# First full DLRM tower kernel: gathers, pairwise dots and three dense layers, pipelined over blocks of 512 samples

A Trainium2 kernel in raw Bass, reviewed for correctness before it was run.

## The reference

~~~python
import numpy as np
import jax
import jax.numpy as jnp
def _softmax(x, axis=-1):
    return jax.nn.softmax(x, axis=axis)
def _gelu(x):
    return jax.nn.gelu(x, approximate=True)
def _silu(x):
    return jax.nn.silu(x)
def _sigmoid(x):
    return jax.nn.sigmoid(x)
def _layernorm(x, axis=-1, eps=1e-05):
    m = jnp.mean(x, axis=axis, keepdims=True)
    v = jnp.var(x, axis=axis, keepdims=True)
    return (x - m) / jnp.sqrt(v + eps)
def _scatter_add(tgt, idx, src, axis=0):
    return tgt.at[idx].add(src)
def _segment_sum(src, seg, n):
    return jax.ops.segment_sum(src, seg, n)
kernel_name = 'mk_dlrm_tower_d1_rec_r8_786a94'
def setup_inputs(seed: int=0):
    np.random.seed(seed)
    _w = jnp.asarray
    def _rec_inputs():
        import jax
        import jax.numpy as jnp
        _tk = jax.random.key(seed)
        dense_ctx = jax.random.normal(jax.random.fold_in(_tk, 190), (2048, 16), jnp.float32)
        ids = jnp.stack([jax.random.randint(jax.random.fold_in(_tk, 200 + f), (2048,), 0, v, jnp.int32) for f, v in enumerate([12500, 12500, 125000, 12500, 1000, 1250, 1250, 12500, 1250, 12500, 1250, 1250, 12500, 1000, 1250, 12500, 1250, 12500, 1000, 1000, 1250, 1000, 1000, 1000, 1250, 1250, 1250])], axis=1)
        tbl_0 = 0.05 * jax.random.normal(jax.random.fold_in(_tk, 500 + 0), (12500, 128), jnp.float32)
        tbl_1 = 0.05 * jax.random.normal(jax.random.fold_in(_tk, 500 + 1), (12500, 128), jnp.float32)
        tbl_2 = 0.05 * jax.random.normal(jax.random.fold_in(_tk, 500 + 2), (125000, 128), jnp.float32)
        tbl_3 = 0.05 * jax.random.normal(jax.random.fold_in(_tk, 500 + 3), (12500, 128), jnp.float32)
        tbl_4 = 0.05 * jax.random.normal(jax.random.fold_in(_tk, 500 + 4), (1000, 128), jnp.float32)
        tbl_5 = 0.05 * jax.random.normal(jax.random.fold_in(_tk, 500 + 5), (1250, 128), jnp.float32)
        tbl_6 = 0.05 * jax.random.normal(jax.random.fold_in(_tk, 500 + 6), (1250, 128), jnp.float32)
        tbl_7 = 0.05 * jax.random.normal(jax.random.fold_in(_tk, 500 + 7), (12500, 128), jnp.float32)
        tbl_8 = 0.05 * jax.random.normal(jax.random.fold_in(_tk, 500 + 8), (1250, 128), jnp.float32)
        tbl_9 = 0.05 * jax.random.normal(jax.random.fold_in(_tk, 500 + 9), (12500, 128), jnp.float32)
        tbl_10 = 0.05 * jax.random.normal(jax.random.fold_in(_tk, 500 + 10), (1250, 128), jnp.float32)
        tbl_11 = 0.05 * jax.random.normal(jax.random.fold_in(_tk, 500 + 11), (1250, 128), jnp.float32)
        tbl_12 = 0.05 * jax.random.normal(jax.random.fold_in(_tk, 500 + 12), (12500, 128), jnp.float32)
        tbl_13 = 0.05 * jax.random.normal(jax.random.fold_in(_tk, 500 + 13), (1000, 128), jnp.float32)
        tbl_14 = 0.05 * jax.random.normal(jax.random.fold_in(_tk, 500 + 14), (1250, 128), jnp.float32)
        tbl_15 = 0.05 * jax.random.normal(jax.random.fold_in(_tk, 500 + 15), (12500, 128), jnp.float32)
        tbl_16 = 0.05 * jax.random.normal(jax.random.fold_in(_tk, 500 + 16), (1250, 128), jnp.float32)
        tbl_17 = 0.05 * jax.random.normal(jax.random.fold_in(_tk, 500 + 17), (12500, 128), jnp.float32)
        tbl_18 = 0.05 * jax.random.normal(jax.random.fold_in(_tk, 500 + 18), (1000, 128), jnp.float32)
        tbl_19 = 0.05 * jax.random.normal(jax.random.fold_in(_tk, 500 + 19), (1000, 128), jnp.float32)
        tbl_20 = 0.05 * jax.random.normal(jax.random.fold_in(_tk, 500 + 20), (1250, 128), jnp.float32)
        tbl_21 = 0.05 * jax.random.normal(jax.random.fold_in(_tk, 500 + 21), (1000, 128), jnp.float32)
        tbl_22 = 0.05 * jax.random.normal(jax.random.fold_in(_tk, 500 + 22), (1000, 128), jnp.float32)
        tbl_23 = 0.05 * jax.random.normal(jax.random.fold_in(_tk, 500 + 23), (1000, 128), jnp.float32)
        tbl_24 = 0.05 * jax.random.normal(jax.random.fold_in(_tk, 500 + 24), (1250, 128), jnp.float32)
        tbl_25 = 0.05 * jax.random.normal(jax.random.fold_in(_tk, 500 + 25), (1250, 128), jnp.float32)
        tbl_26 = 0.05 * jax.random.normal(jax.random.fold_in(_tk, 500 + 26), (1250, 128), jnp.float32)
        _rk = jax.random.fold_in(_tk, 7)
        W_top1 = 0.0521996 * jax.random.normal(jax.random.fold_in(_tk, 801), (367, 512), jnp.float32)
        W_top2 = 0.0441942 * jax.random.normal(jax.random.fold_in(_tk, 802), (512, 256), jnp.float32)
        W_top3 = 0.0625 * jax.random.normal(jax.random.fold_in(_tk, 803), (256, 1), jnp.float32)
        b_top1 = jnp.zeros((512,), jnp.float32)
        b_top2 = jnp.zeros((256,), jnp.float32)
        return (dense_ctx, ids, tbl_0, tbl_1, tbl_2, tbl_3, tbl_4, tbl_5, tbl_6, tbl_7, tbl_8, tbl_9, tbl_10, tbl_11, tbl_12, tbl_13, tbl_14, tbl_15, tbl_16, tbl_17, tbl_18, tbl_19, tbl_20, tbl_21, tbl_22, tbl_23, tbl_24, tbl_25, tbl_26, W_top1, b_top1, W_top2, b_top2, W_top3)
    dense_ctx, ids, tbl_0, tbl_1, tbl_2, tbl_3, tbl_4, tbl_5, tbl_6, tbl_7, tbl_8, tbl_9, tbl_10, tbl_11, tbl_12, tbl_13, tbl_14, tbl_15, tbl_16, tbl_17, tbl_18, tbl_19, tbl_20, tbl_21, tbl_22, tbl_23, tbl_24, tbl_25, tbl_26, W_top1, b_top1, W_top2, b_top2, W_top3 = _rec_inputs()
    def _L0_rec_setup():
        import jax, jax.numpy as jnp
        import numpy as np
        def _tri_indices(num_feas):
            return np.array([i * num_feas + j for j in range(1, num_feas) for i in range(j)], dtype=np.int32)
        key = jax.random.key(seed)
        batch, num_feas, embed_dim = (2048, 27, 128)
        inputs = jax.random.normal(key, (batch, num_feas, embed_dim), dtype=jnp.float32)
        return {'inputs': inputs, 'num_feas': num_feas}
    _L0_rec_all = _L0_rec_setup()
    _L0_rec_in = {k: v for k, v in _L0_rec_all.items() if k in ()}
    del _L0_rec_all
    return {'dense_ctx': dense_ctx, 'ids': ids, 'tbl_0': tbl_0, 'tbl_1': tbl_1, 'tbl_2': tbl_2, 'tbl_3': tbl_3, 'tbl_4': tbl_4, 'tbl_5': tbl_5, 'tbl_6': tbl_6, 'tbl_7': tbl_7, 'tbl_8': tbl_8, 'tbl_9': tbl_9, 'tbl_10': tbl_10, 'tbl_11': tbl_11, 'tbl_12': tbl_12, 'tbl_13': tbl_13, 'tbl_14': tbl_14, 'tbl_15': tbl_15, 'tbl_16': tbl_16, 'tbl_17': tbl_17, 'tbl_18': tbl_18, 'tbl_19': tbl_19, 'tbl_20': tbl_20, 'tbl_21': tbl_21, 'tbl_22': tbl_22, 'tbl_23': tbl_23, 'tbl_24': tbl_24, 'tbl_25': tbl_25, 'tbl_26': tbl_26, 'W_top1': W_top1, 'b_top1': b_top1, 'W_top2': W_top2, 'b_top2': b_top2, 'W_top3': W_top3}
def reference(dense_ctx, ids, tbl_0, tbl_1, tbl_2, tbl_3, tbl_4, tbl_5, tbl_6, tbl_7, tbl_8, tbl_9, tbl_10, tbl_11, tbl_12, tbl_13, tbl_14, tbl_15, tbl_16, tbl_17, tbl_18, tbl_19, tbl_20, tbl_21, tbl_22, tbl_23, tbl_24, tbl_25, tbl_26, W_top1, b_top1, W_top2, b_top2, W_top3):
    import jax
    import jax.numpy as jnp
    def _L0_rec_ref(inputs, num_feas):
        import jax, jax.numpy as jnp
        import numpy as np
        def _tri_indices(num_feas):
            return np.array([i * num_feas + j for j in range(1, num_feas) for i in range(j)], dtype=np.int32)
        dot = jnp.einsum('bnd,bmd->bnm', inputs, inputs)
        idx = jnp.asarray(_tri_indices(num_feas))
        flat = dot.reshape(inputs.shape[0], num_feas * num_feas)
        return flat[:, idx]
    e = jnp.stack([tbl_0[ids[:, 0]], tbl_1[ids[:, 1]], tbl_2[ids[:, 2]], tbl_3[ids[:, 3]], tbl_4[ids[:, 4]], tbl_5[ids[:, 5]], tbl_6[ids[:, 6]], tbl_7[ids[:, 7]], tbl_8[ids[:, 8]], tbl_9[ids[:, 9]], tbl_10[ids[:, 10]], tbl_11[ids[:, 11]], tbl_12[ids[:, 12]], tbl_13[ids[:, 13]], tbl_14[ids[:, 14]], tbl_15[ids[:, 15]], tbl_16[ids[:, 16]], tbl_17[ids[:, 17]], tbl_18[ids[:, 18]], tbl_19[ids[:, 19]], tbl_20[ids[:, 20]], tbl_21[ids[:, 21]], tbl_22[ids[:, 22]], tbl_23[ids[:, 23]], tbl_24[ids[:, 24]], tbl_25[ids[:, 25]], tbl_26[ids[:, 26]]], axis=1)
    z = _L0_rec_ref(e, 27)
    z = z.reshape(z.shape[0], -1)
    h = jnp.concatenate([z, dense_ctx], axis=1)
    h = jnp.maximum(h @ W_top1 + b_top1, 0.0)
    h = jnp.maximum(h @ W_top2 + b_top2, 0.0)
    y = h @ W_top3
    return y
_drawn_inputs = setup_inputs
def setup_inputs(seed=0):
    import zlib
    import numpy as np
    out = dict(_drawn_inputs(seed))
    spreads = {'b_top1': (0.0, 0.1), 'b_top2': (0.0, 0.1)}
    factors = {}
    for name, (base, spread) in spreads.items():
        noise = np.random.default_rng([zlib.crc32(name.encode()), seed]).standard_normal(out[name].shape)
        drawn = base * np.exp(spread * noise) if base else spread * noise
        out[name] = jnp.asarray(drawn.astype(out[name].dtype))
    for name, factor in factors.items():
        out[name] = (out[name] * factor).astype(out[name].dtype)
    return out
~~~

## The kernel

A first version; none has passed the check yet.

The kernel gathers 27 embedding rows per sample and transposes them so that the embedding dimension lies on the partitions. It forms the Gram matrices of four samples per matmul, keeping only the diagonal sample blocks. It packs the strict triangle with the dense features into `flat`, transposes that, and runs the 367-512-256-1 tower with samples on the free dimension. Each engine peels block 0 and loops over the remaining blocks, and the late stages of block s-1 are interleaved with the gathers, transposes and dots of block s under hand-written semaphores.

~~~python
from contextlib import ExitStack
import concourse.bass as bass
from concourse import mybir
P = 128
F32 = mybir.dt.float32
I32 = mybir.dt.int32
ALU = mybir.AluOpType
ACT = mybir.ActivationFunctionType
def dlrm_tower(nc, dense, ids, tables, w1, b1, w2, b2, w3, y):
    B, FEATS = ids.shape
    D = tables[0].shape[1]
    DENSE = dense.shape[1]
    H1, H2 = w2.shape
    FLAT = w1.shape[0]
    PAIRS = FEATS * (FEATS - 1) // 2
    assert D == P and FLAT == PAIRS + DENSE
    TILE = P
    TT = 4
    BLOCK = TILE * TT
    BLOCKS = B // BLOCK
    ROWS = 32
    J = P // ROWS
    G = BLOCK // J
    GT = TILE // J
    N = FEATS - 1
    PER_BANK = 4
    QUADS = -(-FEATS // PER_BANK)
    UNIT = 2 * PER_BANK
    UNITS = GT // UNIT
    ZB = -(-N // PER_BANK)
    KC = -(-FLAT // P)
    C1 = H1 // P
    C2 = H2 // P
    def quad(q):
        return range(q * PER_BANK, min(FEATS, (q + 1) * PER_BANK))
    ctx = ExitStack()
    with ctx:
        def sb(name, shape, dt=F32):
            return ctx.enter_context(nc.sbuf_tensor(name, shape, dt))
        def ps(name, shape):
            return ctx.enter_context(nc.psum_tensor(name, shape, F32))
        def sem(name):
            return ctx.enter_context(nc.semaphore(name))
        idx = sb("idx", [P, TT, FEATS], I32)
        emb = sb("emb", [P, 2, FEATS, D])
        embT = sb("embT", [P, 2, TILE, ROWS])
        gram = sb("gram", [P, N, G])
        flat = sb("flat", [P, J, FLAT])
        flatT = sb("flatT", [P, KC, BLOCK])
        h1T = sb("h1T", [P, C1, BLOCK])
        h2T = sb("h2T", [P, C2, BLOCK])
        y_sb = sb("y_sb", [1, 2, BLOCK])
        w1_sb = sb("w1_sb", [P, KC, H1])
        w2_sb = sb("w2_sb", [P, C1, H2])
        w3_sb = sb("w3_sb", [P, C2])
        b1_sb = sb("b1_sb", [P, C1])
        b2_sb = sb("b2_sb", [P, C2])
        ident = sb("ident", [P, P])
        turn_ps = [ps(f"turn_ps{i}", [P, 512]) for i in range(2)]
        gram_ps = [ps(f"gram_ps{i}", [P, 2, 512]) for i in range(2)]
        late_ps = [ps(f"late_ps{i}", [P, 512]) for i in range(2)]
        ident_zeroed = sem("ident_zeroed")
        ident_ready = sem("ident_ready")
        pad_zeroed = sem("pad_zeroed")
        weights_loaded = sem("weights_loaded")
        idx_loaded = [sem(f"idx_loaded{t}") for t in range(TT)]
        gathered = [[sem(f"gathered{b}_{q}") for q in range(QUADS)] for b in range(2)]
        gather_allowed = sem("gather_allowed")
        turned = sem("turned")
        embT_ready = sem("embT_ready")
        dotted = sem("dotted")
        gram_ready = sem("gram_ready")
        z_turned = sem("z_turned")
        flat_ready = sem("flat_ready")
        dense_loaded = sem("dense_loaded")
        flat_turned = sem("flat_turned")
        flatT_ready = sem("flatT_ready")
        h1_summed = sem("h1_summed")
        h1_ready = sem("h1_ready")
        h2_summed = sem("h2_summed")
        h2_ready = sem("h2_ready")
        y_summed = sem("y_summed")
        y_ready = sem("y_ready")
        y_stored = [sem(f"y_stored{i}") for i in range(2)]
        block = ctx.enter_context(nc.Block())
        def each_block(eng, body):
            body(0)
            with eng.Fori(1, BLOCKS) as s:
                body(s)
        def first(s):
            return isinstance(s, int) and s == 0
        @block.sync
        def _(sp):
            for t in range(TT):
                sp.dma_start(idx[:, t, :], ids[t * TILE:(t + 1) * TILE, :]).then_inc(idx_loaded[t], 16)
            for k in range(KC):
                rows = min(P, FLAT - k * P)
                sp.dma_start(w1_sb[0:rows, k, :], w1[k * P:k * P + rows, :]).then_inc(weights_loaded, 16)
            sp.dma_start(w2_sb[:, :, :], w2.rearrange("(k p) n -> p k n", p=P)).then_inc(weights_loaded, 16)
            sp.dma_start(w3_sb[:, :], w3).then_inc(weights_loaded, 16)
            sp.dma_start(b1_sb[:, :], b1).then_inc(weights_loaded, 16)
            sp.dma_start(b2_sb[:, :], b2).then_inc(weights_loaded, 16)
            def load_dense(s):
                src = dense[bass.ds(s * BLOCK, BLOCK), :].rearrange("(g j) f -> g j f", j=J)
                sp.dma_start(flat[:, :, PAIRS:FLAT], src).then_inc(dense_loaded, 16)
            load_dense(0)
            with sp.Fori(1, BLOCKS) as s:
                for t in range(TT):
                    sp.wait_ge(turned, QUADS * (TT * (s - 1) + t + 1))
                    sp.dma_start(idx[:, t, :], ids[bass.ds(s * BLOCK + t * TILE, TILE), :]).then_inc(idx_loaded[t], 16)
                sp.wait_ge(flat_turned, KC * s)
                load_dense(s)
        @block.gpsimd
        def _(pool):
            pool.memset(ident[:, :], 0.0).then_inc(ident_zeroed, 1)
            pool.wait_ge(ident_zeroed, 1)
            pool.affine_select(out=ident[:, :], in_=ident[:, :], compare_op=ALU.not_equal, fill=1.0, base=0,
                               pattern=[[-1, P]], channel_multiplier=1).then_inc(ident_ready, 1)
            def gathers(s):
                for t in range(TT):
                    pool.wait_ge(idx_loaded[t], 16 * (s + 1))
                    for q in range(QUADS):
                        if not (first(s) and t < 2):
                            pool.wait_ge(turned, QUADS * (TT * s + t - 2) + q + 1)
                        pool.sem_inc(gather_allowed, 1)
                        for f in quad(q):
                            pool.indirect_dma_start(
                                emb[:, t % 2, f, :], None, tables[f][:, :],
                                bass.IndirectOffsetOnAxis(ap=idx[:, t, f:f + 1], axis=0),
                            ).then_inc(gathered[t % 2][q], 16)
            each_block(pool, gathers)
        @block.tensor
        def _(pe):
            pe.wait_ge(ident_ready, 1)
            pe.wait_ge(weights_loaded, 16 * (KC + 4))
            pe.wait_ge(pad_zeroed, 2)
            def turn(s, t):
                for q in range(QUADS):
                    k = t * QUADS + q
                    pe.wait_ge(gathered[t % 2][q], 16 * len(quad(q)) * (2 * s + t // 2 + 1))
                    if not (first(s) and k < 2):
                        pe.wait_ge(embT_ready, QUADS * TT * s + k - 1)
                    for i, f in enumerate(quad(q)):
                        last = pe.transpose(turn_ps[k % 2][:, i * P:(i + 1) * P], emb[:, t % 2, f, :], ident[:, :])
                    last.then_inc(turned, 1)
            def dots(s, t):
                pe.wait_ge(embT_ready, QUADS * (TT * s + t + 1))
                for u in range(UNITS):
                    if not (first(s) and t == 0 and u < 2):
                        pe.wait_ge(gram_ready, UNITS * (TT * s + t) + u - 1)
                    for i in range(UNIT):
                        c = (u * UNIT + i) * J
                        o = gram_ps[u % 2][:, i // PER_BANK, (i % PER_BANK) * J * N:(i % PER_BANK + 1) * J * N]
                        last = pe.matmul(o, embT[:, t % 2, c:c + J, :], embT[:, t % 2, c:c + J, 1:FEATS],
                                         start=True, stop=True)
                    last.then_inc(dotted, 1)
            def turn_dots(s):
                pe.wait_ge(gram_ready, UNITS * TT * (s + 1))
                if not first(s):
                    pe.wait_ge(y_ready, s)
                for z in range(ZB):
                    if z >= 2:
                        pe.wait_ge(flat_ready, ZB * s + z - 1)
                    for i, n in enumerate(range(z * PER_BANK, min(N, (z + 1) * PER_BANK))):
                        last = pe.transpose(late_ps[z % 2][:, i * P:(i + 1) * P], gram[:, n, :], ident[:, :])
                    last.then_inc(z_turned, 1)
            def turn_flat(s):
                pe.wait_ge(flat_ready, ZB * (s + 1))
                pe.wait_ge(dense_loaded, 16 * (s + 1))
                for k in range(KC):
                    rows = min(P, FLAT - k * P)
                    if k >= 2:
                        pe.wait_ge(flatT_ready, KC * s + k - 1)
                    for j in range(J):
                        last = pe.transpose(late_ps[(ZB + k) % 2][0:rows, j * P:(j + 1) * P],
                                            flat[:, j, k * P:k * P + rows], ident[:, :])
                    last.then_inc(flat_turned, 1)
            def layer1(s):
                pe.wait_ge(flatT_ready, KC * (s + 1))
                for c in range(C1):
                    if c >= 2:
                        pe.wait_ge(h1_ready, C1 * s + c - 1)
                    for k in range(KC):
                        rows = min(P, FLAT - k * P)
                        last = pe.matmul(late_ps[(ZB + KC + c) % 2][:, :], w1_sb[0:rows, k, c * P:(c + 1) * P],
                                         flatT[0:rows, k, :], start=(k == 0), stop=(k == KC - 1))
                    last.then_inc(h1_summed, 1)
            def layer2(s):
                pe.wait_ge(h1_ready, C1 * (s + 1))
                for c in range(C2):
                    for k in range(C1):
                        last = pe.matmul(late_ps[(ZB + KC + C1 + c) % 2][:, :], w2_sb[:, k, c * P:(c + 1) * P],
                                         h1T[:, k, :], start=(k == 0), stop=(k == C1 - 1))
                    last.then_inc(h2_summed, 1)
            def layer3(s):
                pe.wait_ge(h2_ready, C2 * (s + 1))
                for k in range(C2):
                    last = pe.matmul(late_ps[(ZB + KC + C1 + C2) % 2][0:1, :], w3_sb[:, k:k + 1], h2T[:, k, :],
                                     start=(k == 0), stop=(k == C2 - 1))
                last.then_inc(y_summed, 1)
            def body(s):
                turn(s, 0)
                if not first(s):
                    turn_dots(s - 1)
                dots(s, 0)
                turn(s, 1)
                if not first(s):
                    turn_flat(s - 1)
                    layer1(s - 1)
                dots(s, 1)
                turn(s, 2)
                if not first(s):
                    layer2(s - 1)
                dots(s, 2)
                turn(s, 3)
                if not first(s):
                    layer3(s - 1)
                dots(s, 3)
            each_block(pe, body)
            turn_dots(BLOCKS - 1)
            turn_flat(BLOCKS - 1)
            layer1(BLOCKS - 1)
            layer2(BLOCKS - 1)
            layer3(BLOCKS - 1)
        @block.vector
        def _(dve):
            for b in range(2):
                dve.memset(embT[:, b, :, FEATS:ROWS], 0.0).then_inc(pad_zeroed, 1)
            def copy_turned(s, t):
                if not (first(s) and t < 2):
                    dve.wait_ge(dotted, UNITS * (TT * s + t - 1))
                for q in range(QUADS):
                    k = t * QUADS + q
                    n = len(quad(q))
                    dve.wait_ge(turned, QUADS * TT * s + k + 1)
                    dve.tensor_copy(
                        embT[:, t % 2, :, q * PER_BANK:q * PER_BANK + n].rearrange("p c f -> p f c"),
                        turn_ps[k % 2][:, 0:n * P].rearrange("p (f c) -> p f c", f=n),
                    ).then_inc(embT_ready, 1)
            def copy_dots(s):
                if not first(s):
                    dve.wait_ge(flat_turned, KC * s)
                for z in range(ZB):
                    dve.wait_ge(z_turned, ZB * s + z + 1)
                    for i, n in enumerate(range(z * PER_BANK + 1, min(N, (z + 1) * PER_BANK) + 1)):
                        at = n * (n - 1) // 2
                        last = dve.tensor_copy(
                            flat[:, :, at:at + n],
                            late_ps[z % 2][:, i * P:(i + 1) * P].rearrange("p (j m) -> p j m", j=J)[:, :, 0:n])
                    last.then_inc(flat_ready, 1)
            def body(s):
                copy_turned(s, 0)
                if not first(s):
                    copy_dots(s - 1)
                for t in range(1, TT):
                    copy_turned(s, t)
            each_block(dve, body)
            copy_dots(BLOCKS - 1)
        @block.scalar
        def _(act):
            def copy_gram(s, t):
                if t == 0 and not first(s):
                    act.wait_ge(z_turned, ZB * s)
                for u in range(UNITS):
                    act.wait_ge(dotted, UNITS * (TT * s + t) + u + 1)
                    g = t * GT + u * UNIT
                    for j in range(J):
                        rows = slice(j * ROWS, (j + 1) * ROWS)
                        src = gram_ps[u % 2][rows, :, 0:PER_BANK * J * N].rearrange(
                            "p b (g j n) -> p b g j n", g=PER_BANK, j=J)[:, :, :, j, :]
                        dst = gram[rows, :, g:g + UNIT].rearrange("p n (b g) -> p b g n", b=2)
                        last = act.copy(dst, src)
                    last.then_inc(gram_ready, 1)
            def copy_flat(s):
                for k in range(KC):
                    rows = min(P, FLAT - k * P)
                    act.wait_ge(flat_turned, KC * s + k + 1)
                    act.copy(flatT[0:rows, k, :], late_ps[(ZB + k) % 2][0:rows, :]).then_inc(flatT_ready, 1)
            def relu1(s):
                for c in range(C1):
                    act.wait_ge(h1_summed, C1 * s + c + 1)
                    act.activation(h1T[:, c, :], late_ps[(ZB + KC + c) % 2][:, :], ACT.Relu,
                                   bias=b1_sb[:, c:c + 1]).then_inc(h1_ready, 1)
            def relu2(s):
                for c in range(C2):
                    act.wait_ge(h2_summed, C2 * s + c + 1)
                    act.activation(h2T[:, c, :], late_ps[(ZB + KC + C1 + c) % 2][:, :], ACT.Relu,
                                   bias=b2_sb[:, c:c + 1]).then_inc(h2_ready, 1)
            def store(s, slot):
                act.wait_ge(y_summed, s + 1)
                act.copy(y_sb[0:1, slot, :].rearrange("a (g j) -> a j g", j=J),
                         late_ps[(ZB + KC + C1 + C2) % 2][0:1, :].rearrange("a (j g) -> a j g", j=J),
                         ).then_inc(y_ready, 1)
                act.wait_ge(y_ready, s + 1)
                act.dma_start(y[bass.ds(s * BLOCK, BLOCK), :].rearrange("n a -> a n"),
                              y_sb[0:1, slot, :]).then_inc(y_stored[slot], 16)
            def body(s):
                copy_gram(s, 0)
                if not first(s):
                    copy_flat(s - 1)
                    relu1(s - 1)
                copy_gram(s, 1)
                if not first(s):
                    relu2(s - 1)
                copy_gram(s, 2)
                if not first(s):
                    if not isinstance(s, int):
                        act.wait_ge(y_stored[0], 16 * (s - 1))
                    store(s - 1, 0)
                copy_gram(s, 3)
            act.wait_ge(weights_loaded, 16 * (KC + 4))
            each_block(act, body)
            copy_flat(BLOCKS - 1)
            relu1(BLOCKS - 1)
            relu2(BLOCKS - 1)
            store(BLOCKS - 1, 1)
            act.wait_ge(y_stored[0], 16 * (BLOCKS - 1))
            act.wait_ge(y_stored[1], 16)
def kernel(**inputs):
    import numpy as np
    import concourse.bacc as bacc
    from concourse.bass_utils import run_bass_kernel_spmd
    arrays = {name: np.ascontiguousarray(a) for name, a in inputs.items()}
    for name in ("b_top1", "b_top2", "W_top3"):
        arrays[name] = np.ascontiguousarray(arrays[name].reshape(-1, P).T)
    nc = bacc.Bacc("TRN2", target_bir_lowering=False, num_devices=1)
    ap = {name: nc.dram_tensor(f"in_{name}", a.shape, mybir.dt.from_np(a.dtype), kind="ExternalInput").ap()
          for name, a in arrays.items()}
    feats = arrays["ids"].shape[1]
    y = nc.dram_tensor("out_y", (arrays["ids"].shape[0], 1), F32, kind="ExternalOutput").ap()
    dlrm_tower(nc, ap["dense_ctx"], ap["ids"], [ap[f"tbl_{f}"] for f in range(feats)], ap["W_top1"], ap["b_top1"],
               ap["W_top2"], ap["b_top2"], ap["W_top3"], y)
    r = run_bass_kernel_spmd(nc, [{f"in_{name}": a for name, a in arrays.items()}], core_ids=[0])
    return r.results[0]["out_y"]
~~~

## The check

The check is the build for the chip, then a run in the instruction-level simulator with its race detector on. The run must end, and the outputs must be finite and agree with the reference within bounds. The ways it can end:

A. it passes
B. a data race: two accesses to the same memory (SBUF, PSUM or DRAM) that nothing orders, a PSUM bank conflict among them
C. a semaphore race: a wait that different increments can meet, or an increment or clear that is not ordered with a wait and can change what the wait sees
D. deadlock or hang: instructions wait on each other for ever, whether the build finds the cycle, the simulator stops, or the run times out
E. NaN or inf turns up in an output or on the way
F. wrong values: finite, but they differ from the reference by more than the check allows
G. a read of memory that was never written or still holds another tile's data, or an access out of bounds
H. the build refuses the kernel: no space, an operand or instruction that the hardware rules do not allow, or a check of the builder such as low-precision accumulation
I. the chip stops the program with an error

## The review, before the run

Constants: 4 blocks of 4 tiles, QUADS=7, UNITS=4, ZB=7, KC=3, C1=4, C2=2.

**Space.** SBUF use is about 113 KiB per partition. PSUM is 2 + 4 + 2 = 8 banks, exactly full. Each tensor is a whole number of banks, and a Gram bank uses 4·104 = 416 of 512 columns.

**Gather and `emb`.** Tile T, quad q waits for `turned` ≥ 7(T-2)+q+1, the reads of the same slot two tiles earlier. PE waits for `16 * len(quad(q)) * (2 * s + t // 2 + 1)`, always the sum of a whole group. The next group on that semaphore starts only after PE has passed this wait, so no partial sum can satisfy it. The last quad has three gathers, and `len` covers that. `gather_allowed` is never waited on and is harmless.

**`idx`.** SP reloads a tile's slice after all 7 of its quads are turned, hence after its gathers completed.

**`turn_ps`.** A block has 28 quads, an even number, so bank parity survives the block boundary. PE waits for `embT_ready` ≥ K-1, the copy of quad K-2.

**`embT`.** DVE waits for `dotted` ≥ 4(T-1), so tile T-2 is consumed. PE waits for 7(T+1) copies. Pad columns 27..31 are zeroed and PE waits for both memsets.

**`gram_ps` and `gram`.** PE waits for `gram_ready` ≥ U-1 and ACT for `dotted` ≥ U+1. ACT overwrites `gram` only after `z_turned` ≥ 7s. `turn_dots` waits for all 16 units of its block. Only the last of the four ACT copies increments, which suffices on an in-order engine.

**`late_ps`, used by five stages: the place of least trust.**
- Dots transposes alternate banks 0 and 1, gated by `flat_ready` ≥ 7s+z-1.
- Flat transposes use banks 1, 0, 1 after all seven dots copies.
- Layer 1 uses 0, 1, 0, 1 after all of `flatT_ready`, then `h1_ready` ≥ 4s+c-1.
- Layer 2 uses 0, 1 after all of `h1_ready`.
- Layer 3 uses 0 after both `h2_ready`.
- The next dots transposes wait for `y_ready` ≥ s, so bank 0 is free. Bank 1 was released before layer 3.

No two engines meet in one bank.

**`flat`.** `copy_dots` and the dense load both wait for `flat_turned` ≥ 3s. They may overlap in time, but columns 0..350 and 351..366 are disjoint bytes.

**`flatT`, `h1T`, `h2T`.** Each rewrite follows a semaphore raised by PE after its last read of the old contents.

**`y_sb`.** Blocks 0..2 use slot 0 with waits of 0, 16 and 32 on `y_stored[0]`. Block 3 uses slot 1. The final waits are 48 and 16. The store's DMA waits for `y_ready`.

**Deadlock.** In body(s), PE runs turn 0, dots transposes, dots 0, turn 1, flat transposes and layer 1, dots 1, and so on. DVE and ACT hold the matching work in compatible order. SP's `flat_turned` wait needs only tiles 0 and 1 of block s, whose indices it has already issued. The tail's dense load needs `flat_turned` ≥ 9, raised inside body(3). No cycle remains.

**Layout.** Sample = 4g+j throughout. `at = n * (n - 1) // 2` with m<n matches the reference's triangle order. The store turns (j g) back into (g j). The host reshape of biases and `W_top3` matches `[p, c]`.

**Unwritten reads and PSUM bits.** Every column read is written. Several `start=True` matmuls share a Gram bank, but none accumulates. The Trainium skill's PSUM page says the start flag clears bits, not data. Layer sums have one open group per bank.

**Build.** The ACT copy has three free dimensions and starts at partitions 0, 32, 64 or 96. The dots matmul takes 3-D stationary and moving operands against a flat output of 104 columns. Register-valued waits are numerous. These depend on the builder and cannot be fully closed from the code.

**Numerics.** Everything is fp32 with short sums.

Chances: A 66%, B 8%, C 5%, D 4%, E 1%, F 3%, G 2%, H 10%, I 1%.

Forecast: A

## The result

The version passed the check.

## Why

The version passed: it built, the simulated run ended, the race detector reported nothing, and the values agreed. No earlier try and no run with a part left out is shown. The account below is therefore read from the code, and every slip named in it is marked "not run".

**Gathers on shared semaphores.** Up to four gathers raise one `gathered[t % 2][q]`. PE waits for the sum of the whole group, `16 * len(quad(q)) * (2 * s + t // 2 + 1)`. The next group on that semaphore sits behind `pool.wait_ge(turned, QUADS * (TT * s + t - 2) + q + 1)`, which PE raises only after passing its own wait. Increments of two groups therefore never mix.

The last quad has three features, and `len(quad(q))` gives 48. With a fixed 4 (not run), PE in `turn(0, 0)`, q = 6, would wait for 64. Pool reaches the next gathers on that semaphore at t = 2, q = 6, behind `turned` ≥ 7. `turned` stops at 6, so the two would wait for ever.

**`late_ps`, two banks for five stages.** Within the dots transposes, `pe.wait_ge(flat_ready, ZB * s + z - 1)` holds PE until the copy of quad z-2 has left the bank. With `z - 2` (not run), the wait at z = 2 would be for 7s, already met. PE could then write bank 0 while DVE still reads z = 0.

Between stages the offsets keep the alternation: flat transposes use 1, 0, 1, layer 1 uses 0, 1, 0, 1, layer 2 uses 0, 1 and layer 3 uses 0. Each stage starts behind the full count of the stage before.

Bank 0 after layer 3 is guarded twice. `pe.wait_ge(y_ready, s)` covers it directly. `pe.wait_ge(gram_ready, UNITS * TT * (s + 1))` also covers it, because ACT runs `store(s - 1, 0)` before `copy_gram(s, 3)`, as long as ACT's order counts.

**`gram` and `gram_ps`.** Unit U = 4T+u waits for `gram_ready` ≥ U-1, so unit U-2 has been copied out of its pair of banks. ACT starts a new block's `gram` only after `act.wait_ge(z_turned, ZB * s)`, when all transposes of the old block are done.

**Loop edges.** With a register `s`, `first(s - 1)` is false even at s = 1. The waits then ask for `y_ready` ≥ 0 and `flat_turned` ≥ 0, which pass at once. Slot 0 of `y_sb` waits for 0, 16 and 32 over the three trips and 48 at the end. The tail uses slot 1.

**SP against PE.** In trip s, SP issues all four index loads before it waits for `flat_turned` ≥ 3s. PE raises that count after `turn(s, 1)`, which needs only tiles 0 and 1 of the same block, so there is no cycle.

**Numbers.** The matmul puts sample j's rows at partitions 32j+m. ACT picks the matching `j` block of columns, and `at = n * (n - 1) // 2` gives the reference's triangle order. Samples run as 4g+j in the slices `c:c + J` of `dots`, in `load_dense` and in the `y_sb` side of the final reorder, `"a (g j) -> a j g"`. Writing `y_sb` straight from PSUM order would permute the outputs (not run).

**Not settled.** The pass does not show which waits are necessary. Nothing shown says what `pool.sem_inc(gather_allowed, 1)` is for, since no line waits on it.

## On a chip

The code lets gathers for two tiles, up to 54 indirect copies of 128 rows, be outstanding on the Pool queue. The Trainium skill's "Debugging Trainium Hangs" lists too many descriptors for the Pool queue's SBUF carveout as a cause of hangs, and nothing shown says whether the simulator models that limit. No chip run is shown, so timing and the accuracy of fp32 matmuls there also stay open.

## The review in hindsight

The forecast was right. The step that decided it was following `late_ps` through all five stages with bank numbers and a wait for nearly every change of owner (the `flatT_ready` wait at k = 2 of the flat transposes is not named), ending in "No two engines meet in one bank." The deadlock paragraph also did real work: it placed SP's `flat_turned` wait against the tiles PE needs, and it checked the tail's count of 9.

The largest remaining chance, 10% on the build, was put on the multi-dimensional operands of the Gram copy and the dots matmul and on the register-valued waits. The pass closes that, since the builder accepted all three.

One small point can be corrected and one can be added. "SBUF use is about 113 KiB per partition" mixes units: the tensors sum to 113,344 bytes, or about 110.7 KiB, far from the limit either way. The review also gave `y_ready` ≥ s as the reason bank 0 is free and did not notice that the `gram_ready` wait just above it already implies this through ACT's program order. Neither affects the conclusion.

## What to carry to other kernels

When several DMAs raise one semaphore, check that the wait asks for the exact sum of the group, short last group included, and that the next group cannot start before this one has fully landed. The Trainium skill's "DMA: Bandwidth & Descriptors" shows why: increments of two transfers in flight can fill a count before the earlier one has fully landed.
When a few PSUM banks serve many stages, write out the bank index at every stage boundary and name the wait that frees it. For a peeled loop, evaluate every wait at the first register trip and in the tail.
